# A change to a kernel

A Trainium2 kernel in Tile. Each change is traced through the code before it is run; then its result is given, and at the end why.

## The reference

~~~python
import numpy as np
import jax
import jax.numpy as jnp
def _softmax(x, axis=-1):
    return jax.nn.softmax(x, axis=axis)
def _gelu(x):
    return jax.nn.gelu(x, approximate=True)
def _silu(x):
    return jax.nn.silu(x)
def _sigmoid(x):
    return jax.nn.sigmoid(x)
def _layernorm(x, axis=-1, eps=1e-05):
    m = jnp.mean(x, axis=axis, keepdims=True)
    v = jnp.var(x, axis=axis, keepdims=True)
    return (x - m) / jnp.sqrt(v + eps)
def _scatter_add(tgt, idx, src, axis=0):
    return tgt.at[idx].add(src)
def _segment_sum(src, seg, n):
    return jax.ops.segment_sum(src, seg, n)
kernel_name = 'mk_gnn_resnorm_d1_gnn_r8_658456'
def setup_inputs(seed: int=0):
    np.random.seed(seed)
    _w = jnp.asarray
    def _rec_inputs():
        import jax
        import jax.numpy as jnp
        _gk = jax.random.key(seed)
        x = -0.0005121 + 1.001 * jax.random.normal(jax.random.fold_in(_gk, 1), (12500, 64), jnp.float32)
        src = jax.random.randint(jax.random.fold_in(_gk, 2), (400000,), 0, 12500, jnp.int32)
        dst = jnp.minimum((12500 * jax.random.uniform(jax.random.fold_in(_gk, 3), (400000,)) ** 2.0).astype(jnp.int32), 99999)
        _o = jnp.argsort(dst, stable=True)
        src = src[_o]
        dst = dst[_o]
        edge_attr_64 = -9.77346e-05 + 0.999888 * jax.random.normal(jax.random.fold_in(_gk, 12), (400000, 64), jnp.float32)
        return (x, src, dst, edge_attr_64)
    x, src, dst, edge_attr_64 = _rec_inputs()
    def _L0_gnn_setup():
        import jax, jax.numpy as jnp
        import numpy as np
        N_NODES = 6250
        N_EDGES = 100000
        NDIM_IN = 64
        EDIM = 64
        NDIM_OUT = 64
        key = jax.random.key(seed)
        ks = jax.random.split(key, 8)
        def xav(k, shape):
            fan_in, fan_out = (shape[0], shape[-1])
            std = np.sqrt(2.0) * np.sqrt(2.0 / (fan_in + fan_out))
            return jax.random.normal(k, shape, dtype=jnp.float32) * std
        return {'nfeats': jax.random.normal(ks[0], (N_NODES, NDIM_IN), dtype=jnp.float32), 'efeats': jax.random.normal(ks[1], (N_EDGES, EDIM), dtype=jnp.float32), 'W_ne': xav(ks[2], (NDIM_IN + EDIM, NDIM_OUT)), 'W_attn': xav(ks[3], (2 * NDIM_IN + EDIM, 1)), 'b_attn': jnp.zeros((1,), dtype=jnp.float32), 'W_out': xav(ks[4], (NDIM_IN + NDIM_OUT, NDIM_OUT)), 'src': jax.random.randint(ks[5], (N_EDGES,), 0, N_NODES, dtype=jnp.int64 if jax.config.jax_enable_x64 else jnp.int32), 'dst': jax.random.randint(ks[6], (N_EDGES,), 0, N_NODES, dtype=jnp.int64 if jax.config.jax_enable_x64 else jnp.int32)}
    _L0_gnn_all = _L0_gnn_setup()
    _L0_gnn_in = {k: v for k, v in _L0_gnn_all.items() if k in ('W_ne', 'W_attn', 'b_attn', 'W_out')}
    del _L0_gnn_all
    return {'x': x, 'src': src, 'dst': dst, 'edge_attr_64': edge_attr_64, 'L0_gnn_W_ne': _L0_gnn_in['W_ne'], 'L0_gnn_W_attn': _L0_gnn_in['W_attn'], 'L0_gnn_b_attn': _L0_gnn_in['b_attn'], 'L0_gnn_W_out': _L0_gnn_in['W_out']}
def reference(x, src, dst, edge_attr_64, L0_gnn_W_ne, L0_gnn_W_attn, L0_gnn_b_attn, L0_gnn_W_out):
    import jax
    import jax.numpy as jnp
    def _L0_gnn_ref(nfeats, efeats, W_ne, W_attn, b_attn, W_out, src, dst):
        import jax, jax.numpy as jnp
        import numpy as np
        N_NODES = 6250
        N_EDGES = 100000
        NDIM_IN = 64
        EDIM = 64
        NDIM_OUT = 64
        N = nfeats.shape[0]
        h_src = nfeats[src]
        h_dst = nfeats[dst]
        z_att = jnp.concatenate([h_src, h_dst, efeats], axis=-1)
        e = jax.nn.leaky_relu(z_att @ W_attn + b_attn, negative_slope=0.01)[:, 0]
        m = jnp.concatenate([h_src, efeats], axis=-1) @ W_ne
        emax = jax.ops.segment_max(e, dst, num_segments=N)
        ex = jnp.exp(e - emax[dst])
        denom = jax.ops.segment_sum(ex, dst, num_segments=N)
        alpha = ex / denom[dst]
        z = jax.ops.segment_sum(alpha[:, None] * m, dst, num_segments=N)
        out = jax.nn.relu(jnp.concatenate([nfeats, z], axis=-1) @ W_out)
        return out
    x = _layernorm(x + _L0_gnn_ref(x, edge_attr_64, L0_gnn_W_ne, L0_gnn_W_attn, L0_gnn_b_attn, L0_gnn_W_out, src, dst), axis=-1)
    return x
_drawn_inputs = setup_inputs
def setup_inputs(seed=0):
    import zlib
    import numpy as np
    out = dict(_drawn_inputs(seed))
    spreads = {}
    factors = {}
    for name, (base, spread) in spreads.items():
        noise = np.random.default_rng([zlib.crc32(name.encode()), seed]).standard_normal(out[name].shape)
        drawn = base * np.exp(spread * noise) if base else spread * noise
        out[name] = jnp.asarray(drawn.astype(out[name].dtype))
    for name, factor in factors.items():
        out[name] = (out[name] * factor).astype(out[name].dtype)
    return out
~~~

## The kernel

This version passes the check below. Parts that the changes do not touch are left out, as marked.

~~~python
from contextlib import ExitStack, nullcontext
import concourse.bass as bass
import concourse.tile as tile
from concourse import mybir
from concourse.bass import ds
from concourse.masks import make_identity
from concourse._compat import with_exitstack
F32 = mybir.dt.float32
I32 = mybir.dt.int32
AF = mybir.ActivationFunctionType
OP = mybir.AluOpType
AX = mybir.AxisListType
P = 128
T = 4
GE = P * T
# ... lines 16 to 21 left out
S = 48
BG = 32
BIG = 6
LOWS = 6
SG = 4
BS = 16
DO = BS + 1
# ... lines 29 to 40 stand in the diff
NOD = NODS[-1][1]
DBL = 2
HB = 4
RING = 2048
# ... lines 45 to 52 left out
def sorted_path(ctx, tc, x, dst, idx, edge, w_ne, w_attn, b_attn, w_out, out, flag):
    nc = tc.nc
    N, D = x.shape
    E = edge.shape[0]
    NB = (N + P - 1) // P
    NFULL = N // P
    TAIL = N - NFULL * P
    NG = idx.shape[0]
    REST = E - (NG - 1) * GE
    RP = REST // T
    assert REST == P and NG % BG
    within = "a destination is a node"
    const = ctx.enter_context(tc.tile_pool(name="const", bufs=1))
    dram = ctx.enter_context(tc.tile_pool(name="dram", bufs=1, space=bass.MemoryType.DRAM))
# ... lines 67 to 74 left out
    DG = sum(ROUNDS)
    BD = max(ROUNDS)
    assert DO + BD <= BG
    begins = [sum(ROUNDS[:d]) for d in range(DB + 1)]
    left = NG - DG - sum(sizes)
    while left > 0:
        sizes.insert(0, min(left, BS))
        left -= sizes[0]
    starts = [DG + sum(sizes[:k]) for k in range(len(sizes))]
    def width(g):
        q = min(1.0, (g + 1) / NG)
# ... lines 86 to 91 stand in the diff
    def nodes_of(g):
        return next(n for upto, n in NODS if g < upto)
    def each_of(g):
        return next(n for upto, n in EACHS if g < upto)
# ... lines 96 to 100 left out
    edges_ = sorted({*begins, *(upto for upto, _ in NODS), *(upto for upto, _ in EACHS)})
    spans = list(zip(edges_, edges_[1:]))
# ... lines 103 to 117 left out
    wins = [dram.tile([P, S], F32, name=f"wins{k}") for k in range((NG + P - 1) // P)]
# ... lines 119 to 133 left out
    places = const.tile([P, NB * NOD], I16, name="places")
    nc.gpsimd.iota(places, pattern=[[1, NB * NOD]], base=0, channel_multiplier=0,
                   allow_small_or_imprecise_dtypes=True)
    s_src = const.tile([P, NB], F32, name="s_src")
    low, place = (const.tile([P, T, DG], F32, name=n) for n in ("low", "place"))
    high, slot_ = (const.tile([P, T, DG], BF16, name=n) for n in ("high", "slot_"))
# ... lines 140 to 150 left out
    counts = const.tile([P, NB, ND], F32, name="counts")
# ... lines 152 to 159 left out
    feats = loop.enter_context(tc.tile_pool(name="feats", bufs=ZB))
    tiny = loop.enter_context(tc.tile_pool(name="tiny", bufs=2))
    psum = loop.enter_context(tc.tile_pool(name="psum", bufs=2, space=bass.MemoryType.PSUM))
    def cut(bank, *widths):
        at, out_ = 0, []
        for w in widths:
            out_.append(bank[:, at:at + w])
            at += w
        assert at <= 512
        return out_
    fixed = psum.tile([P, 512], F32, name="fixed", bufs=1)
    slots, w_edge, alpha, win, ysum, scrap = cut(fixed, S, D, T * BG, SG * S, SG * T, 8)
    w_edge = w_edge.unsqueeze(1)
    alpha0 = alpha
    alpha = alpha.rearrange("p (t g) -> p t g", t=T)
    win = win.rearrange("p (g s) -> p g s", g=SG)
    ysum = ysum.rearrange("p (g t) -> p g t", g=SG)
    soft = psum.tile([P, 512], F32, name="soft", bufs=1)
# ... lines 178 to 189 stand in the diff
        for a, b in zip(begins, begins[1:]):
            nc.sync.dma_start(out=srcs[:, a:b], in_=idx[a:b].rearrange("g p c -> p g c"))
        return srcs
    def dense_limits():
        fit = pre.tile([P, 2, DG], F32, name="fit", bufs=1)
        at = 0
        for upto, n in NODS:
            nc.gpsimd.memset(fit[:, 0, at:upto], 1.0 - n)
            nc.gpsimd.memset(fit[:, 1, at:upto], -float(min(FIT, n)))
# ... lines 199 to 205 stand in the diff
        nc.scalar.activation(ends_, srcs[:, :, T:2 * T].rearrange("p g t -> p t g"), AF.Copy)
        nc.vector.tensor_scalar(parted[0], ids_, 7, None, op0=OP.logical_shift_right)
        nc.scalar.activation(high, parted[0], AF.Copy)
        nc.vector.tensor_scalar(parted[1], ids_, P - 1, None, op0=OP.bitwise_and)
        nc.scalar.activation(low, parted[1], AF.Copy)
        def wide(a):
            return a.unsqueeze(1).to_broadcast([P, T, DG])
        nc.vector.tensor_tensor(slot_, ends_, wide(d0b[:, 0:DG]), op=OP.subtract)
        nc.vector.tensor_tensor(ends_, slot_, wide(fit[:, 0]), op=OP.add)
        nc.vector.tensor_reduce(fars[:, NK:NK + 1], ends_, axis=AX.XY, op=OP.max)
        nc.vector.tensor_tensor(place, high, wide(fit[:, 1]), op=OP.mult)
        nc.vector.tensor_tensor(place, place, slot_, op=OP.subtract)
# ... lines 218 to 225 stand in the diff
        srcs = chunks.tile([P, BS, 2 * T], I32, name="srcs", bufs=3)
        last = g0 + G == NG
        if last:
            nc.vector.memset(srcs, 0)
            nc.sync.dma_start(out=srcs[0:RP, G - 1], in_=idx[NG - 1, P - RP:P])
        for a in range(0, G - last, SG if k == 0 else G):
            b = min(a + (SG if k == 0 else G), G - last)
            nc.sync.dma_start(out=srcs[:, a:b], in_=idx[g0 + a:g0 + b].rearrange("g p c -> p g c"))
        return srcs
    def as_floats(k, srcs):
        G = sizes[k]
        nc.scalar.activation(pp[:, :, 0:G], srcs[:, 0:G, T:2 * T].rearrange("p g t -> p t g"), AF.Copy)
    def slots_of(k):
        g0, G = starts[k], sizes[k]
        drel = chunks.tile([P, T, BG], F32, name="drel", bufs=3)
        nc.vector.tensor_tensor(drel[:, :, 0:G], pp[:, :, 0:G],
                                d0b[:, g0:g0 + G].unsqueeze(1).to_broadcast([P, T, G]), op=OP.subtract)
# ... lines 243 to 248 left out
    def in_turn(loads):
        ahead_ = None
        for load in loads:
            if ahead_ is not None:
                tc.add_manual_dep(load.ins, ahead_.name,
                                  mybir.DependencyInfo(mybir.DependencyClass.Sync, mybir.DependencyReason.DATA),
# ... lines 255 to 261 stand in the diff
                                      "(g p t) f -> p g (t f)", p=P, t=T))
                for a in range(0, whole, HALF))
        if whole < n:
            nc.sync.dma_start(out=ze[0:RP, n - 1],
                              in_=edge[E - REST:E, :].rearrange("(p t) f -> p t f", t=T))
        return ze
    issued = []
    def gather(g0, n, srcs, b0, plain):
        zx = feats.tile([P, SG, T, EW + D], F32, name="zx")
        for g in range(n):
            for t in range(T):
                r = RP if g0 + g == NG - 1 else P
                at = srcs[0:r, g0 + g - b0, t:t + 1]
                issued.append(nc.gpsimd.indirect_dma_start(
                    out=zx[0:r, g, t, 1:EW] if plain else zx[0:r, g, t, 0:EW], out_offset=None,
                    in_=x[:, :] if plain else table[:, :],
                    in_offset=bass.IndirectOffsetOnAxis(ap=at, axis=0)).ins)
# ... lines 279 to 284 left out
    def ahead_of(g0, n, b0):
        Sk = widths[starts.index(b0)]
        ze = early.pop(g0) if g0 in early else edges(g0, n)
        wrow = tiny.tile([P, SG, S], F32, name="wrow")[:, :, 0:Sk]
        for k in range(g0 // P, (g0 + n - 1) // P + 1):
            a, b1 = max(g0, k * P), min(g0 + n, (k + 1) * P)
            by = nc.sync if b0 > DG else nc.scalar
            by.dma_start(out=wrow[:, a - g0:b1 - g0, :],
                              in_=wins[k][a - k * P:b1 - k * P, 0:Sk].unsqueeze(0).to_broadcast([P, b1 - a, Sk]))
        fetched[g0] = ze, wrow
    def rows_of(g0, n):
        assert g0 + n < NG or n == 1
        return RP if g0 + n == NG else P
    def scores(g0, n, zx, drel, b0, plain):
# ... lines 299 to 301 left out
        ze, wrow = fetched.pop(g0)
        nc.scalar.activation(win[0:r, 0:n, 0:Sk], wrow[0:r, 0:n, :], AF.Copy)
        nc.scalar.activation(zx[0:r, 0:n, :, EW:EW + D], ze[0:r, 0:n], AF.Copy)
# ... lines 305 to 318 left out
        at = pr[:, :, :, 0:Sk]
# ... lines 320 to 325 left out
    def dense_edges(g0, n, name, by_group):
# ... lines 327 to 334 left out
        else:
            def one(g):
                at = (to[:, g // 2 * 2 * T:(g // 2 * 2 + 2) * T].rearrange("p (t g) f -> p t g f", g=2)[:, :, g % 2, :]
# ... lines 338 to 355 left out
        nc.scalar.activation(flat_, row, AF.Square, bias=p_col)
# ... lines 357 to 365 left out
    def look_rows(g0, n, loads):
        ed, wrow = loads
        many = nodes_of(g0)
        assert many == nodes_of(g0 + n - 1)
        pr = feats.tile([P, SG, T, D], F32, name="pr", bufs=1)
        total = tiny.tile([P, 2, EACH, T], F32, name="total")[:, :, 0:n]
        nc.vector.tensor_tensor(pr[:, 0:n], ed[:, 0:n], w_edge.unsqueeze(1).to_broadcast([P, n, T, D]), op=OP.mult)
        nc.vector.tensor_reduce(total[:, 0], pr[:, 0:n], axis=AX.X, op=OP.add)
        at = pr[:, 0].rearrange("p t f -> p (t f)")[:, 0:n * T * many].rearrange("p (g t n) -> p g t n", g=n, n=many)
        nc.vector.tensor_tensor(at, slots[:, 0:many].unsqueeze(1).unsqueeze(1).to_broadcast([P, n, T, many]),
                                slot_[:, :, g0:g0 + n].rearrange("p t g -> p g t").unsqueeze(3).to_broadcast([P, n, T, many]),
                                op=OP.is_equal)
        nc.vector.tensor_tensor(at, at, wrow[:, 0:n].unsqueeze(2).to_broadcast([P, n, T, many]), op=OP.mult)
        nc.vector.tensor_reduce(total[:, 1], at, axis=AX.X, op=OP.add)
        y0 = kept_at(g0)
        nc.vector.tensor_tensor(y_dense[:, :, y0:y0 + n].rearrange("p t g -> p g t"), total[:, 0], total[:, 1], op=OP.add)
    def look_scores(g, found):
        pr = feats.tile([P, SG, T, D], F32, name="pr", bufs=1)
        hits = pr.rearrange("p g t f -> p (g t f)")[:, 0:T * NB].rearrange("p (t h) -> p t h", t=T)
        nc.vector.tensor_tensor(hits, count_[:, 0:NB].unsqueeze(1).to_broadcast([P, T, NB]),
                                high[:, :, g:g + 1].to_broadcast([P, T, NB]), op=OP.is_equal)
# ... lines 387 to 391 left out
    def dense_counts(g):
        highs, lows = [], []
        wide = NB * min(FIT, nodes_of(g))
        for t in range(T):
            hi = big().rearrange("l p t -> l (p t)")[:, 0:wide]
            nc.scalar.activation(hi, places[:, 0:wide], AF.Square, bias=place[:, t, g:g + 1])
            nc.scalar.activation(hi, hi, AF.Relu, scale=-1.0, bias=1.0)
            lows.append(work.tile([P, P], F32, name="lows", bufs=LOWS))
            nc.vector.tensor_scalar(lows[t], count_, low[:, t, g:g + 1], kept[:, t, kept_at(g):kept_at(g) + 1],
                                    op0=OP.is_equal, op1=OP.mult)
            highs.append(hi)
# ... lines 403 to 415 stand in the diff
            rel[0:1, g:g + 1], engines=(EngineType.DVE,), min_val=0, max_val=ND - nodes_of(g),
            skip_runtime_bounds_check_because=within)
# ... lines 418 to 426 stand in the diff
            skip_runtime_bounds_check_because=within)
        at = counts[:, :, ds(vs[0], 1)]
        nc.vector.tensor_scalar(at, at, fac, None, op0=OP.mult)
    def dense_weights(g0, n):
        many = nodes_of(g0)
        w = tiny.tile([P, T * EACH * NOD], F32, name="wd", bufs=1)[:, 0:T * EACH * many]
        w = w.rearrange("p (t g n) -> p t g n", t=T, n=many)
        for j in range(n):
            nc.vector.tensor_tensor(w[:, :, j], slots[:, 0:many].unsqueeze(1).to_broadcast([P, T, many]),
                                    slot_[:, :, g0 + j:g0 + j + 1].to_broadcast([P, T, many]), op=OP.is_equal)
# ... lines 437 to 439 left out
    def node_of(g):
        _, vs = nc.values_load_multi_w_load_instructions(
            dn[0:1, g:g + 1], engines=(EngineType.DVE,), min_val=0, max_val=DN - 1,
            skip_runtime_bounds_check_because=within)
        return vs[0]
    def edge_products(g0, n, ep, w, bank_):
        many = nodes_of(g0)
        z = bank_[:, T * NB:T * NB + (n + n % 2) * many].rearrange("p (g n) -> p g n", n=many)
        flat_ = ep.rearrange("p a f -> p (a f)")
        for h in range(0, n, 2):
            of = flat_[:, h * T * D:min(h + 2, EACH) * T * D]
# ... lines 451 to 454 left out
            for i, (rows_, cols) in enumerate(steps):
                nc.tensor.matmul(z[:, h:h + 2], rows_, cols, start=(i == 0), stop=(i + 1 == len(steps)), skip_group_check=True)
        return g0, n, z
    def edge_sum(g0, n, z):
        for c in range(n + n % 2):
            of = slice(c % 2 * D, (c % 2 + 1) * D)
            at = acce[of, ds(node_of(g0 + min(c, n - 1)), nodes_of(g0))]
            nc.vector.tensor_tensor(at, at, z[of, c, :], op=OP.add)
    def node_products(g0):
        pairs = psum.tile([P, SG, P], F32, name="pg", bufs=4).rearrange("p a b -> p (a b)")
        for h0 in range(0, NB, HC):
            m = min(HC, NB - h0)
            nc.tensor.matmul(pairs[0:m * ND, 0:m * D], counts[:, h0:h0 + m, :].rearrange("l h n -> l (h n)"),
                             xall[:, h0:h0 + m, 1:EW], start=(h0 == 0), stop=(h0 + m == NB), skip_group_check=True)
# ... lines 469 to 483 left out
    def node_sum(g0, z):
        at = accd[0:D, ds(node_of(g0), ND)]
        nc.vector.tensor_tensor(at, at, z, op=OP.add)
# ... lines 487 to 498 left out
    def neighbours(k, d=None):
        g0, G = starts[k], sizes[k]
# ... lines 501 to 506 left out
        for to, g0, n in rows_:
            for h in range(HQ):
# ... lines 509 to 513 left out
                if n > r0:
                    at = dst[(g0 + r0) * GE + h * P - 1:(g0 + r0) * GE + h * P]
# ... lines 516 to 528 left out
        nc.scalar.activation(same, step, AF.Relu, bias=1.0)
# ... lines 530 to 533 left out
        nc.scalar.activation(mask, pen, AF.Relu, bias=1.0)
# ... lines 535 to 687 left out
    def add_in(g0, n, pg, b0, fac):
        Sk = widths[starts.index(b0)]
        _, vs = nc.values_load_multi_w_load_instructions(
# ... lines 691 to 699 left out
    before = ExitStack()
# ... lines 701 to 733 left out
    nc.sync.dma_start(out=meet, in_=dst[DG * GE - 1:DG * GE + 1].unsqueeze(0))
    sd = pre.tile([P, NB], F32, name="sd", bufs=1)
    NW = len(wins)
    d0p = pre.tile([P, NW], I32, name="d0p", bufs=1)
    wks = [counts.rearrange("p h n -> p (h n)")[:, k * S:(k + 1) * S] for k in range(NW)]
    nc.scalar.activation(w_dst, attn[:, D:2 * D], AF.Copy)
    nc.scalar.activation(w_src, attn[:, 0:D], AF.Copy)
# ... lines 741 to 743 left out
    with before:
        def window(k):
            nc.gpsimd.indirect_dma_start(
                out=wks[k], out_offset=None, in_=sdflat.rearrange("(r s) -> r s", s=S),
                in_offset=bass.IndirectOffsetOnAxis(ap=d0p[:, k:k + 1], axis=1))
        def dots(c0, c1, by, to):
            prod = pre.tile([P, 2 * CB, D], F32, name="prod")
            n = c1 - c0
            nc.vector.tensor_tensor(prod[:, :n, :], xall[:, c0:c1, 1:EW],
                                    by.unsqueeze(1).to_broadcast([P, n, D]), op=OP.mult)
# ... lines 754 to 758 left out
        nc.scalar.dma_start(out=sdflat[NB * P:SD].unsqueeze(0), in_=zero)
        nc.sync.dma_start(out=d0p[:, 0:NW - 1], in_=dst[0:(NW - 1) * P * GE].rearrange("(k p e) -> p k e", p=P, e=GE)[:, :, 0])
        nc.sync.dma_start(out=d0p[0:NG - (NW - 1) * P, NW - 1:NW],
                          in_=dst[(NW - 1) * P * GE:E].rearrange("(e o) -> e o", o=1)[0:E - (NW - 1) * P * GE:GE, :])
        with tc.manual_schedule(engines={EngineType.DVE, EngineType.Pool, EngineType.Activation, EngineType.PE, EngineType.SP}):
            lots0 = [(g0, SG) for g0 in range(DG, DG + sizes[0], SG)]
            ahead = [gather(g0, n, lists[0], DG, True) for g0, n in lots0[:2]]
            for c0 in range(0, NB, CB):
                dots(c0, min(c0 + CB, NB), w_dst, sd[:, c0:min(c0 + CB, NB)])
            nc.vector.tensor_scalar(sd, sd, b_col, None, op0=OP.add)
            psd = psum.tile([P, SG, P], F32, name="pg", bufs=4)[0:NB, 0, :]
            nc.tensor.transpose(psd, sd, ident)
            sdt = pre.tile([NB, P], F32, name="sdt", bufs=1)
# ... lines 772 to 778 stand in the diff
                dots(c0, c1, w_src, xall[:, c0:c1, 0])
                nc.sync.dma_start(
                    out=table[c0 * P:c1 * P, :].rearrange("(b p) f -> p b f", p=P),
                    in_=xall[:, c0:c1, :])
            pwt = psum.tile([P, SG, P], F32, name="pg", bufs=4)
# ... lines 784 to 793 left out
            for g0 in range(0, NG, 3 * P):
                n = min(3 * P, NG - g0)
                pb = psum.tile([P, SG, P], F32, name="pg", bufs=4).rearrange("p k n -> p (k n)")
                nc.tensor.matmul(pb[:, :n], ones_row, d0f[:, g0:g0 + n], start=True, stop=True)
                nc.scalar.activation(d0b[:, g0:g0 + n], pb[:, :n], AF.Copy)
            nc.vector.tensor_scalar(dn, d0f[:, 0:DG + 1], float(DN - 1), None, op0=OP.min)
            relf = pre.tile([1, DG], F32, name="relf", bufs=1)
            at = 0
            for n, many in CHUNKS:
                chunked = [a.rearrange("o (c g) -> o c g", g=n) for a in (relf[:, at:at + n * many], d0f[:, at:at + n * many])]
                nc.vector.tensor_tensor(chunked[0], chunked[1], chunked[1][:, :, 0:1].to_broadcast([1, many, n]), op=OP.subtract)
                at += n * many
            room = pre.tile([1, DG], F32, name="room", bufs=1)
            for a, b in spans:
                nc.vector.memset(room[:, a:b], float(ND - nodes_of(a)))
            over_ = pre.tile([1, DG], F32, name="over_", bufs=1)
            nc.vector.tensor_tensor(over_, relf, room, op=OP.subtract)
            nc.vector.tensor_reduce(fars[0:1, NK + len(spans):NK + len(spans) + 1], over_, axis=AX.X, op=OP.max)
# ... lines 812 to 820 stand in the diff
            parted_row = pre.tile([DG, P, T], I32, name="parted_row", bufs=1)
            nc.vector.tensor_scalar(parted_row, ids[:, :, 0:T], P - 1, None, op0=OP.bitwise_and)
            low_row = pre.tile([DG, P, T], BF16, name="low_row", bufs=1)
            nc.scalar.activation(low_row, parted_row, AF.Copy)
# ... lines 825 to 828 left out
            nc.vector.tensor_tensor(of_next[:, 2:3], of_next[:, 2:3], of_next[:, 3:4], op=OP.is_equal)
# ... lines 830 to 832 left out
            nc.vector.tensor_scalar(earlies[:, NK + 2:NK + 3], d0b[:, DG:DG + 1], -1.0, float(DN - 1), op0=OP.mult, op1=OP.add)
        last_of_front = nc.vector.memset(scrap_row, 0.0).ins
    work = loop.enter_context(tc.tile_pool(name="work", bufs=2))
# ... lines 836 to 838 left out
    def late_of(k):
        nc.vector.tensor_scalar(lates[:, k:k + 1], d0b[:, starts[k] + sizes[k] - 1:starts[k] + sizes[k]],
                                float(S - RING - zeroed[-1] * P), None, op0=OP.add)
    def raised():
# ... lines 843 to 848 left out
        pbad = psum.tile([P, SG, P], F32, name="pg", bufs=4)[0:1, 0, 0:4]
# ... lines 850 to 872 left out
    def x_part(c0, xtt, po, opens):
        for j in range(0, size_of(c0), 2):
            nc.tensor.matmul(po[:, j:j + 2, :], xtt[:, j // 2, :], twice, start=opens and j == 0, stop=False,
                             skip_group_check=True)
# ... lines 877 to 884 left out
    def behind_front(c0, po):
        unwrap(c0)
        for j in range(size_of(c0)):
            nc.tensor.matmul(po[:, j, :], sums_of(c0, j), both, start=False, stop=True,
                             skip_group_check=True)
        return c0, po
    def finish2(c0, xtt):
# ... lines 892 to 895 left out
        for j in range(n):
            nc.tensor.matmul(po[:, j, :], sums_of(c0, j), both, start=False, stop=bool(c0), skip_group_check=True)
            if not c0:
                nc.tensor.matmul(po[:, j, :], acce[:, j * P:(j + 1) * P], edge_both, start=False, stop=True,
                                 skip_group_check=True)
# ... lines 901 to 934 left out
    due = [[] for _ in sizes]
    k = 0
    for c0 in (DBL, *range(NBC, NB, NBC)):
        share = min(1.0, (c0 + size_of(c0)) * P / N) ** 0.5
        need = E * share + LATE * (E * share * (1.0 - share)) ** 0.5 + GE / 4
        while k + 1 < len(sizes) and starts[k + 1] * GE < need:
            k += 1
        due[k].append(c0)
    with loop:
        carry = None
        done = []
        lots = [[(g0, min(SG, b0 + G - g0)) for g0 in range(b0, b0 + G, SG)] for b0, G in zip(starts, sizes)]
# ... lines 947 to 951 left out
        def add_up(most=SG * BG):
            while sums and most:
# ... lines 954 to 960 left out
        def some_products():
            if later:
                k, g0, n, zx, w, b0, fac, g, pg = later[0]
                pg = bank(k) if pg is None else pg
                upto = min(n, g + SG // 2)
                products(k, pg, zx, w, range(g, upto), n=n if g == 0 else None)
                later[0][7:] = [upto, pg]
                if upto == n:
                    later.pop(0)
                    behind.append((g0, n, pg, b0, fac))
        looks, counting, open_counts = list(range(DG)), [], []
# ... lines 972 to 980 stand in the diff
            for n in range(4):
                next(steps)
                between_(n)
            try:
                next(steps)
                assert False
            except StopIteration as end:
                return end.value
        with tc.manual_schedule(engines={EngineType.PE, EngineType.DVE, EngineType.Activation, EngineType.SP, EngineType.Pool}):
            ready, turns = {}, []
            resting, batch_looks, batch_counts = None, [], []
            for k in range(2):
                as_floats(k, lists[k])
# ... lines 994 to 1000 stand in the diff
            for k, G in enumerate(sizes):
                b0 = starts[k]
                final = k + 1 == len(sizes)
                srcs, drel = lists.pop(k), ready.pop(k)
                more = k + 2 < len(sizes)
                if more:
# ... lines 1007 to 1013 stand in the diff
                    resting = at_rest.pop(0) if at_rest and joined is None and len(alike(list(counting))) == len(counting) else None
                    assert resting is None or resting + 1 < DB or cleaned[-1] >= 2 * NBC
                if k + 1 < len(sizes):
# ... lines 1017 to 1020 left out
                for i, (g0, n) in enumerate(lots[k]):
                    if g0 in follows:
                        ahead_of(*follows[g0])
                    if k and i == 0 and batch_looks:
                        loads = look_loads(batch_looks[0], len(batch_looks))
                        rows_ahead = [look_row(batch_looks[0])]
# ... lines 1027 to 1033 stand in the diff
                    if i == 0:
                        if chunk_of is not None:
                            opened = node_products(chunk_of)
                        if edges_of or batch_looks or chunk_of is not None:
# ... lines 1038 to 1040 left out
                    parts.append((g0, n, tiles[i], hot))
                    if k and i == 1 and (batch_looks or batch_counts or joined is not None):
                        add_up()
                    if k and i < min(2, len(batch_looks)):
                        turns.append(look_turn(rows_ahead.pop(0)))
                        if i + 1 < len(batch_looks):
                            rows_ahead.append(look_row(batch_looks[i + 1]))
                    if k and i == 1 and batch_looks:
                        seen.append((batch_looks[0], look_products(turns.pop(0), shared)))
                    if k == 1 and i == 1:
# ... lines 1051 to 1058 stand in the diff
                        finish3(*open_)
                        open_ = None
                    if i == 0:
                        about = lines_of(*about)
                        if turned_x:
                            ready_x, turned_x = finish1(*turned_x), None
                        if due[k] and not final:
                            nc.vector.tensor_scalar(earlies[:, k:k + 1], d0b[:, starts[k + 1]:starts[k + 1] + 1],
                                                    -float((due[k][-1] + size_of(due[k][-1])) * P), None, op0=OP.add)
# ... lines 1068 to 1072 left out
                    if resolved_at is not None and not looks and not counting and not batch_counts and k >= resolved_at + 1:
# ... lines 1074 to 1080 left out
                    if final and i == 1:
                        assert block0 == ()
# ... lines 1083 to 1086 left out
                        assert NB - NBC // 2 <= c0 < NB
                        x1 = finish1(*finish0(c0))
                        fronts.append(front(*x1, pps[:, 3 * P:512].rearrange("p (j d) -> p j d", d=D), False))
                node_z = None
                def dense_step(n):
# ... lines 1092 to 1099 left out
                    if n in (0, 3):
                        while open_counts:
                            dense_sum(*open_counts.pop(0))
                    if n > 1 and behind:
                        sums.append(behind.pop(0))
                    add_up(1)
                    for _ in range(2 if n == 0 else 1):
# ... lines 1107 to 1114 left out
                    if n + 1 < len(batch_looks):
                        if n:
                            turns.append(look_turn(rows_ahead.pop(0)))
                            if n + 2 < len(batch_looks):
# ... lines 1119 to 1125 stand in the diff
                    at = node_of(fac_at[0])
                    for a1 in (accd[:, ds(at, 1)], acce[:, ds(at, 1)]):
                        nc.vector.tensor_scalar(a1, a1, fac_d, None, op0=OP.mult)
                    fac_d = None
                if joined is not None:
                    d, dense_carry = joined, carry_d
                    nc.scalar.activation(kept[:, :, kept_at(begins[d]):kept_at(begins[d]) + ROUNDS[d]], alpha[:, :, DO:DO + ROUNDS[d]], AF.Copy)
                    if joint is not None:
                        assert fac_d is None
# ... lines 1135 to 1138 left out
                while later:
# ... lines 1140 to 1143 left out
                assert not seen and (not final or not open_counts)
                sums.extend(behind)
                behind.clear()
                if final:
                    for i, (g0, n, zx, w) in enumerate(lasts):
                        pg = bank(k)
                        products(k, pg, zx, w, range(n), rows_of(g0, n), n)
                        sums.append((g0, n, pg, b0, fac if i == 0 else None))
# ... lines 1152 to 1154 left out
                if batch_counts:
                    edges_of = (batch_counts[0], len(batch_counts), rows_again,
                                dense_weights(batch_counts[0], len(batch_counts)))
                    if batch_counts[-1] + 1 in chunk_ends:
                        chunk_of = batch_counts[-1] + 1 - chunk_ends[batch_counts[-1] + 1]
# ... lines 1160 to 1162 left out
                if done and ready_x:
                    assert done.pop(0) == ready_x[0]
# ... lines 1165 to 1189 left out
def general_path(ctx, tc, x, dst, idx, edge, w_ne, w_attn, b_attn, w_out, out):
    nc = tc.nc
    N, D = x.shape
    E = edge.shape[0]
    NB = (N + P - 1) // P
    NFULL = N // P
    TAIL = N - NFULL * P
    NG = idx.shape[0]
# ... lines 1198 to 1200 left out
    const = ctx.enter_context(tc.tile_pool(name="const", bufs=1))
    dram = ctx.enter_context(tc.tile_pool(name="dram", bufs=1, space=bass.MemoryType.DRAM))
# ... lines 1203 to 1234 left out
    with tc.tile_pool(name="pre", bufs=2) as pre:
# ... lines 1236 to 1262 left out
    with tc.tile_pool(name="rng", bufs=1) as rng, \
            tc.tile_pool(name="rngp", bufs=1, space=bass.MemoryType.PSUM) as rngp:
# ... lines 1265 to 1288 left out
        hi = rng.tile([P, 1], F32, name="hi")
        nc.vector.tensor_scalar(lo, part, float(P), None, op0=OP.mult)
# ... lines 1291 to 1296 left out
        nc.vector.tensor_scalar(met, pmin, hi, None, op0=OP.is_le)
# ... lines 1298 to 1331 left out
    work = ctx.enter_context(tc.tile_pool(name="work", bufs=2))
    tiny = ctx.enter_context(tc.tile_pool(name="tiny", bufs=4))
# ... lines 1334 to 1369 left out
        nc.scalar.activation(pen, pd, AF.Abs, bias=negslot, scale=FAR)
# ... lines 1371 to 1379 left out
    def maxima(b, pd, pen, psc):
# ... lines 1381 to 1391 left out
        bias = tiny.tile([P, 3], F32, name="bias")
        nc.vector.tensor_scalar(bias, sb, top, None, op0=OP.subtract)
        nc.vector.tensor_copy(sb[:, 2:3], top)
        nc.scalar.activation(pd, m, AF.Exp, bias=bias[:, 0:1])
        low = work.tile([P, T, P], F32, name="low")
        nc.scalar.activation(low, m, AF.Exp, bias=bias[:, 1:2], scale=SLOPE)
# ... lines 1398 to 1417 left out
    with tc.tile_pool(name="psum", bufs=2, space=bass.MemoryType.PSUM) as psum:
# ... lines 1419 to 1446 left out
    with tc.tile_pool(name="fin", bufs=2) as fin, \
            tc.tile_pool(name="finp", bufs=2, space=bass.MemoryType.PSUM) as finp:
# ... lines 1449 to 1537 left out
def kernel(x, src, dst, edge_attr_64, L0_gnn_W_ne, L0_gnn_W_attn, L0_gnn_b_attn, L0_gnn_W_out):
# ... lines 1539 to 1554 left out
    for name, a in arrays.items():
        a = np.ascontiguousarray(a)
        maps[f"in_{name}_dram"] = a
        args.append(nc.dram_tensor(f"in_{name}_dram", a.shape, mybir.dt.from_np(a.dtype),
                                   kind="ExternalInput").ap())
    args.append(nc.dram_tensor("out_0_dram", arrays["x"].shape, F32, kind="ExternalOutput").ap())
# ... lines 1561 to 1564 left out
~~~

## The check

Each version is built for the chip and then run in the instruction-level simulator with its race detector on. The run must end, and the outputs must be finite and agree with the reference within bounds. A version can fail by a data race, a semaphore race, a deadlock, NaN or inf, wrong values, a read of memory that it has not written, or a refusal by the build. The simulator fills memory that was never written with NaN and refuses most reads of bytes that still belong to an earlier tile. Tile gives a tile its slot at its first write; tiles of one tag take their slots in the order in which the code first writes them, while other ready work may be reordered; a deadlock over slots is found when the kernel is built. The race detector takes semaphore waits and drains, with what follows from them, as order. Queue order serves between TensorE's matmuls and transposes, except in the row-tile case below; on another engine it does not order a compute instruction's write after an earlier compute instruction's read, whatever the distance. It also counts as data races, when nothing orders them, two engines on one PSUM bank and 32-partition quadrant, reads included; two matmuls from different row tiles of one tiling mode into one bank and quadrant; and two Pool instructions in which different Q7 cores both read or both write the same 16 partitions, the cores being counted from each operand's start partition. A wait on an engine's compute instruction covers its earlier compute instructions. Most reads of SBUF or PSUM bytes last written under another tensor's name are refused, padding included.

## Change 1, to the kernel above

~~~diff
--- before.py
+++ after.py
@@ -29,12 +29,12 @@
 HQ = 4
 EW = 65
 ZB = 8
-ROUNDS = (12, 12, 12, 12, 12, 12, 12, 12, 8)
+ROUNDS = (12, 12, 12, 12, 12, 12, 12, 12, 12, 12)
 DB = len(ROUNDS)
-EACHS = ((104, 3),)
-EACH = EACHS[0][1]
-CHUNKS = ((36, 1), (12, 2), (6, 1), (9, 1), (6, 4), (5, 1))
-NODS = ((18, 2), (36, 3), (60, 4), (87, 5), (104, 6))
+EACHS = ((84, 4), (120, 3))
+EACH = max(n for _, n in EACHS)
+CHUNKS = ((36, 1), (12, 2), (8, 3), (6, 6))
+NODS = ((16, 2), (36, 3), (60, 4), (87, 5), (108, 6), (120, 7))
 FIT = 5
 ND = 32
 HC = 4
@@ -86,6 +86,7 @@
         return min(S, int(42 * q + 7) // 4 * 4)
     widths = [width(b0 + G) for b0, G in zip(starts, sizes)]
     NK = len(sizes)
+    SOON = (starts[1] - 1) // P + 1
     chunk_sizes = [n for n, many in CHUNKS for _ in range(many)]
     chunk_ends = {sum(chunk_sizes[:c + 1]): n for c, n in enumerate(chunk_sizes)}
     assert HC * ND == P and HC * D <= 512 and sum(chunk_sizes) == DG == NODS[-1][0]
@@ -178,12 +179,12 @@
     yraw, ev, scan1, scan2 = cut(soft, T * BG, P, P, P)
     yraw = yraw.rearrange("p (t g) -> p t g", t=T)
     lines = psum.tile([P, 512], F32, name="lines", bufs=1)
-    ends, ini, pp, w_src = cut(lines, 2 * P, 8, T * BS, D)
+    ends, ini, pp, w_src, seventh = cut(lines, 2 * P, 8, T * BS, D, NB)
     pp = pp.rearrange("p (t g) -> p t g", t=T)
     ends = ends[0:1].rearrange("o (k i) -> o k i", k=2)
     pps = psum.tile([P, 512], F32, name="pps", bufs=1)
     pens, sixth, count_ = cut(pps, 2 * P, P, P)
-    sixth, w_dst = sixth[:, 0:NB], sixth[:, 0:D]
+    more_nodes, w_dst = (sixth[:, 0:NB], seventh), sixth[:, 0:D]
     pens = pens[0:1].rearrange("o (k i) -> o k i", k=2)
     def dense_list():
         srcs = pre.tile([P, DG, 2 * T], I32, name="dense_srcs", bufs=1)
@@ -199,7 +200,7 @@
             at = upto
         return fit
     def dense_places(srcs, fit):
-        assert max(n for _, n in NODS) <= FIT + 1
+        assert max(n for _, n in NODS) <= FIT + len(more_nodes)
         ids_ = srcs[:, :, 0:T].rearrange("p g t -> p t g")
         parted = [pre.tile([P, T, DG], I32, name="parted") for _ in range(2)]
         ends_ = pre.tile([P, T, DG], F32, name="ends_", bufs=1)
@@ -218,8 +219,9 @@
         for a, b in spans:
             if nodes_of(a) > FIT:
                 moved = pre.tile([P, T, b - a], F32, name="moved", bufs=1)
-                nc.vector.tensor_scalar(moved, high[:, :, a:b], FIT - 1.0, -float(FIT * (NB - 1)), op0=OP.mult, op1=OP.add)
-                nc.vector.scalar_tensor_tensor(moved, slot_[:, :, a:b], float(FIT), moved, op0=OP.is_equal, op1=OP.mult)
+                nc.vector.tensor_scalar(moved, slot_[:, :, a:b], 1.0 - NB, None, op0=OP.mult)
+                nc.vector.scalar_tensor_tensor(moved, high[:, :, a:b], FIT - 1.0, moved, op0=OP.mult, op1=OP.add)
+                nc.vector.scalar_tensor_tensor(moved, slot_[:, :, a:b], FIT - 0.5, moved, op0=OP.is_ge, op1=OP.mult)
                 nc.vector.tensor_tensor(place[:, :, a:b], place[:, :, a:b], moved, op=OP.add)
     def listed(k):
         g0, G = starts[k], sizes[k]
@@ -255,7 +257,7 @@
                                   reason="one large load in flight")
             ahead_ = load.ins
     def edges(g0, n):
-        ze = feats.tile([P, SG, T, D], F32, name="ze", bufs=3)
+        ze = feats.tile([P, SG, T, D], F32, name="ze", bufs=2)
         whole = min(n, NG - 1 - g0)
         in_turn(nc.sync.dma_start(out=ze[:, a:min(a + HALF, whole)].rearrange("p g t f -> p g (t f)"),
                                   in_=edge[(g0 + a) * GE:(g0 + min(a + HALF, whole)) * GE, :].rearrange(
@@ -403,13 +405,14 @@
         to = psum.tile([P, SG, P], F32, name="pg", bufs=4).rearrange("p a b -> p (a b)")[:, 0:wide]
         for t in range(T):
             nc.tensor.matmul(to, lows[t], highs[t], start=(t == 0), stop=(t == T - 1))
-        if nodes_of(g) > FIT:
+        for j in range(nodes_of(g) - FIT):
+            at = wide + j * NB
             hi = big().rearrange("l p t -> l (p t)")[:, 0:T * NB].rearrange("l (t h) -> l t h", t=T)
             for t in range(T):
-                nc.scalar.activation(hi[:, t], places[:, wide:wide + NB], AF.Square, bias=place[:, t, g:g + 1])
+                nc.scalar.activation(hi[:, t], places[:, at:at + NB], AF.Square, bias=place[:, t, g:g + 1])
             nc.scalar.activation(hi, hi, AF.Relu, scale=-1.0, bias=1.0)
             for t in range(T):
-                nc.tensor.matmul(sixth, lows[t], hi[:, t], start=(t == 0), stop=(t == T - 1), skip_group_check=True)
+                nc.tensor.matmul(more_nodes[j], lows[t], hi[:, t], start=(t == 0), stop=(t == T - 1), skip_group_check=True)
         return g, to
     def dense_sum(g, to):
         _, vs = nc.values_load_multi_w_load_instructions(
@@ -418,9 +421,9 @@
         n = min(FIT, nodes_of(g))
         at = counts[:, :, ds(vs[0], n)]
         nc.vector.tensor_tensor(at, at, to.rearrange("p (h n) -> p h n", n=n), op=OP.add)
-        if nodes_of(g) > FIT:
-            at = counts[:, :, ds(vs[0] + FIT, 1)]
-            nc.vector.tensor_tensor(at, at, sixth.unsqueeze(2), op=OP.add)
+        for j in range(nodes_of(g) - FIT):
+            at = counts[:, :, ds(vs[0] + FIT + j, 1)]
+            nc.vector.tensor_tensor(at, at, more_nodes[j].unsqueeze(2), op=OP.add)
     def dense_keep(g, fac):
         _, vs = nc.values_load_multi_w_load_instructions(
             rel[0:1, g:g + 1], engines=(EngineType.DVE,), min_val=0, max_val=ND - nodes_of(g),
@@ -772,7 +775,7 @@
             nc.vector.tensor_copy(sdt, psd)
             nc.scalar.dma_start(out=sdflat[0:NB * P].rearrange("(b p) -> b p", p=P), in_=sdt)
             neighbours(0)
-            for g0, n in lots0[:3]:
+            for g0, n in lots0[:2]:
                 early[g0] = edges(g0, n)
             for c0 in range(0, NB, 2 * CB):
                 c1 = min(c0 + 2 * CB, NB)
@@ -812,9 +815,10 @@
             nc.vector.tensor_tensor(relf, relf, room, op=OP.min)
             nc.vector.tensor_scalar(rel, relf, 0.0, None, op0=OP.max)
             nc.vector.tensor_scalar(d0i, d0i, RING - 1, None, op0=OP.bitwise_and)
-            window(0)
+            for k in range(SOON):
+                window(k)
             ahead += [gather(g0, n, lists[0], DG, True) for g0, n in lots0[2:]]
-            for k in range(1, NW):
+            for k in range(SOON, NW):
                 window(k)
             nc.scalar.activation(s_src, xall[:, :, 0], AF.Copy)
             nc.scalar.activation(count_, places[:, 0:P], AF.Copy)
@@ -972,9 +976,9 @@
         seen, dense_carry, resolved_at, at_rest = [], None, None, []
         joined = None
         loads = rows_again = None
-        def alike(todo):
+        def alike(todo, ends_=chunk_ends):
             n = 0
-            while n < min(each_of(todo[0]) if todo else 0, len(todo)) and not (n and todo[n] in edges_) and not (n and todo[n] in chunk_ends):
+            while n < min(each_of(todo[0]) if todo else 0, len(todo)) and not (n and todo[n] in edges_) and not (n and todo[n] in ends_):
                 n += 1
             return [todo.pop(0) for _ in range(n)]
         def drawn(steps, between_):
@@ -994,7 +998,8 @@
                 ready[k] = slots_of(k)
             about = between(0)
             at_ends(*about)
-            nc.scalar.dma_start(out=wins[0], in_=wks[0])
+            for k in range(SOON):
+                nc.scalar.dma_start(out=wins[k], in_=wks[k])
             ahead_of(*flat[0])
             turned_x, ready_x, open_ = finish0(DBL), None, None
             block0 = edges_of = chunk_of = opened = fac_d = summed = shared = None
@@ -1007,7 +1012,7 @@
                     lists[k + 2] = listed(k + 2)
                 if k:
                     joined = resting
-                    batch_looks = alike(looks)
+                    batch_looks = alike(looks, ())
                     batch_counts = alike(counting)
                     if batch_looks and batch_looks[-1] + 1 in begins:
                         at_rest.append(round_of(batch_looks[-1]))
@@ -1027,7 +1032,7 @@
                     if joined is not None and i == 0:
                         nc.scalar.activation(yraw[:, :, DO:DO + ROUNDS[joined]], y_dense[:, :, kept_at(begins[joined]):kept_at(begins[joined]) + ROUNDS[joined]], AF.Copy)
                     if k == 0 and i == len(lots[k]) - 1:
-                        for j in range(1, NW):
+                        for j in range(SOON, NW):
                             m = min(P, NG - j * P)
                             nc.sync.dma_start(out=wins[j][0:m, :], in_=wks[j][0:m])
                     hot = scores(g0, n, tiles[i], drel, b0, k == 0)
@@ -1051,8 +1056,9 @@
                         nc.vector.memset(counts, 0.0)
                     if k and i == 2 and batch_looks:
                         look_rows(batch_looks[0], len(batch_looks), loads)
-                    if k and i == 1 and batch_counts:
-                        open_counts.append(dense_counts(batch_counts[0]))
+                    if k and i in (1, 2):
+                        for g in batch_counts[i - 1:i] if i == 1 or len(batch_counts) > 3 else ():
+                            open_counts.append(dense_counts(g))
                     if i == 3 and batch_counts:
                         rows_again = dense_edges(batch_counts[0], len(batch_counts), "ep", False)
                     if open_ and i == (0 if final or chunk_of is not None else 1):
@@ -1119,7 +1125,7 @@
                                 rows_ahead.append(look_row(batch_looks[n + 2]))
                         seen.append((batch_looks[n + 1], look_products(turns.pop(0), spare())))
                     if n > 1:
-                        for g in batch_counts[1:2] if n == 2 else batch_counts[2:]:
+                        for g in batch_counts[-2:-1] if n == 2 and len(batch_counts) > 2 else batch_counts[1:][-1:] if n == 3 else ():
                             open_counts.append(dense_counts(g))
                 fac, joint, carry, carry_d = drawn(softmax(k, about, carry, joined, dense_carry if joined is not None else None), dense_step)
                 if fac_d is not None and k > fac_at[1]:
~~~

### Trace

1. The hunks, in order.
 - Constants: ROUNDS ten 12s (DG 104 to 120), EACHS (84,4),(120,3), EACH 3 to 4, new CHUNKS, NODS up to 7 (NOD 7).
 - `SOON`: how many `wins` tiles are made early.
 - PSUM: `seventh` (NB columns) in bank `lines`; `more_nodes` pairs it with `sixth` in `pps`.
 - `dense_places`: limit FIT + 2, new `moved` arithmetic.
 - `edges`: tag `ze` bufs 3 to 2; front loads `lots0[:2]`.
 - `dense_counts`, `dense_sum`: loops over nodes beyond FIT.
 - `window` calls and `wins` stores split at SOON.
 - `alike` takes its end set; looks ignore chunk ends.
 - `dense_counts` calls: slots i=1, i=2, n=2, n=3.

2. Constants. ROUNDS sum to 120; CHUNKS 36+24+24+36 = 120; NODS ends at 120. The assert `sum(chunk_sizes) == DG == NODS[-1][0]` holds. `DO + BD` = 17+12 = 29, at most 32. NG = 782, REST = 128. The remainder put in `sizes` changes by 16 = BS, so `sizes[0]` is unchanged and there is one batch fewer. This closes.

3. Do the new data ranges fit? dst is 12500·u², so edge e lies near node 12500·(e/400000)². Group 119 runs from node 290.0 to 294.9, so 6 or 7 nodes. Chunk 76..84 spans 118 to 144; chunk 114..120 spans 266 to 295. The last group of a chunk starts at about 22 to 24, within ND minus 5 to 7. The limits match the data, and `rel` is clipped with min and max against `room`.

4. Do dense nodes leave the area of block 0? DBL = 2 gives 256 nodes if `size_of(0)` is DBL, and dense work now ends near 295 where it ended near 221. `acce[:, j * P:(j + 1) * P]` is added only for `not c0`. The width DN, `sums_of` and `finish2`'s start are left out. `dn` is clipped to DN-1, and `earlies[:, NK + 2:NK + 3]` holds DN-1 minus the first streaming node, a guard that looks tied to `flag`. Too small a DN would be likely to send the run to `general_path`. The printed lines show no loss, but this is the main open point.

5. PSUM widths. `cut(lines, 2 * P, 8, T * BS, D, NB)`: 256+8+64+64+98 = 490, at most 512. `more_nodes[1]` is [P, 98], one bank. A `start=True` there clears the written-bits of bank `lines` but not data, as the Trainium skill's PSUM page states. The four matmuls stand together in PE order, so only a group left open in `lines` around them would suffer; none is printed. `pp` and `ends` keep their data. Tile serialises engines on the same bank of one tile. VectorE takes one PSUM tensor input in `at + more_nodes[j]`, since `counts` is SBUF. Legal.

6. `moved`. Place must be -(5h+s) for s below 5 and -(sNB+h) for s = 5, 6. The delta is 4h - s(NB-1). New code: slot·(1-NB), then high·4 added, then masked by slot ≥ 4.5. For s = 5 this equals the old formula; for s = 6 the bias matches `at = wide + NB` plus h. `places` has NB·7 columns, so index 6·98+97 = 685 stays inside 686. `moved` is written before each read. Closed.

7. Are the `sixth`/`seventh` buffers overwritten while open? Two counts are open together when i=1 and i=2 both run, which needs `len(batch_counts) > 3`. Batches of 4 exist only below group 84, where nodes_of is at most 5, so `range(nodes_of(g) - FIT)` is empty. From 87 on, batches hold 3: index 0 at i=1, summed at n=0; index 1 at n=2, summed at n=3; index 2 after that sum. The last stays open beyond the softmax, as the old `[2:]` left it for batches of 3. The sum before the next batch must stand in left-out lines, since `node_products(chunk_of)` at the next i=0 needs complete counts.

8. Coverage. Length 4: 0, 1, then `[-2:-1]` = 2, then `[1:][-1:]` = 3. Length 3: 0, 1, 2. Length 2: 0, then 1 at n=3. Length 1: 0 only. Every group is counted once.

9. Slots of `pg` (4). With 4 counts, two `pg` tiles are open from i=1/i=2 to n=0; `shared` may hold one and `opened` one: four in all. At i=1 `add_up()` drains earlier sums. Whether a fifth is first written before a release depends on `finish1` and lines 1038 to 1058, partly left out. A deadlock is possible, not shown.

10. Look steps with four rows: turns 0 and 1 at i=0, 1; row 2 turned at n=1, row 3 at n=2; `seen` gets its last entry at n=2, leaving n=3 to drain it before `assert not seen`. Batches cannot cross NODS or round edges, because `edges_` still stops them; chunk ends do not matter to looks.

11. Odd batches with EACH = 4. For n = 3, h = 2, `min(h + 2, EACH)` now takes 512 columns where it took 256. Does this read group 3 of `ep`, unwritten? `edge_sum` reads z columns 2 and 3 with `min(c, n - 1)`, so the lone group is split by t over both halves; `steps`, and the rest of `one(g)`, are left out. A branch on n reads only the first 256 columns; a branch on EACH would be wrong. `n + n % 2` shows that oddness is handled by n. Not settled.

12. `ze` with two slots. Front loads take both. At i=0 the second is popped; at i=1 `edges` for lot 2 waits for lot 0, whose readers, `zx[...] ... ze[0:r, 0:n]` on ScalarE among them, are already written. Later one is in use and one ahead. No cycle, given `ahead_of(*flat[0])` preloads one lot only.

13. `wins`. Batch 0 covers groups 120 to starts[1]-1; SOON = 2 whenever sizes[0] is 9 or more. Both windows precede the remaining gathers on Pool, and ScalarE stores both before `ahead_of(*flat[0])`. With sizes[0] from 5 to 8 the look-ahead to batch 1 would read `wins[1]` before its store; the initial `sizes` are left out. `wks` lies in `counts`, first cleared at k=1. Closed for SOON = 2.

14. Space: `ze` returns 4096 B per partition; low, place, high, slot_ add 768 B, `dense_srcs` 512 B in `pre`, `places` 196 B, `wd` 160 B; an `ed` growth of about 1 KiB a buffer is plausible. The total cannot be formed.

15. Weighing: arithmetic, coverage, bank widths and window order all close. The riskiest new access is `more_nodes[j]` with several counts open, closed by `len(batch_counts) > 3` together with EACHS and NODS. What remains (odd batches, `pg` slots, DN) sits in left-out lines and shows no printed failure. The forecast is a pass with real doubt.

Verdict before the run: it passes the check (chance of passing: 66 in 100).

### Result

The version passed the check.

## Why change 1 passed

A near version produced NaN or inf:

~~~text
NonfiniteError: wins1_88 has 6144 nan elements, 100%
~~~

From that version to this one:

~~~diff
--- before.py
+++ after.py
@@ -87,4 +87,5 @@
     widths = [width(b0 + G) for b0, G in zip(starts, sizes)]
     NK = len(sizes)
+    SOON = (starts[1] - 1) // P + 1
     chunk_sizes = [n for n, many in CHUNKS for _ in range(many)]
     chunk_ends = {sum(chunk_sizes[:c + 1]): n for c, n in enumerate(chunk_sizes)}
@@ -775,5 +776,5 @@
             nc.scalar.dma_start(out=sdflat[0:NB * P].rearrange("(b p) -> b p", p=P), in_=sdt)
             neighbours(0)
-            for g0, n in lots0[:3]:
+            for g0, n in lots0[:2]:
                 early[g0] = edges(g0, n)
             for c0 in range(0, NB, 2 * CB):
@@ -815,7 +816,8 @@
             nc.vector.tensor_scalar(rel, relf, 0.0, None, op0=OP.max)
             nc.vector.tensor_scalar(d0i, d0i, RING - 1, None, op0=OP.bitwise_and)
-            window(0)
+            for k in range(SOON):
+                window(k)
             ahead += [gather(g0, n, lists[0], DG, True) for g0, n in lots0[2:]]
-            for k in range(1, NW):
+            for k in range(SOON, NW):
                 window(k)
             nc.scalar.activation(s_src, xall[:, :, 0], AF.Copy)
@@ -997,5 +999,6 @@
             about = between(0)
             at_ends(*about)
-            nc.scalar.dma_start(out=wins[0], in_=wks[0])
+            for k in range(SOON):
+                nc.scalar.dma_start(out=wins[k], in_=wks[k])
             ahead_of(*flat[0])
             turned_x, ready_x, open_ = finish0(DBL), None, None
@@ -1030,5 +1033,5 @@
                         nc.scalar.activation(yraw[:, :, DO:DO + ROUNDS[joined]], y_dense[:, :, kept_at(begins[joined]):kept_at(begins[joined]) + ROUNDS[joined]], AF.Copy)
                     if k == 0 and i == len(lots[k]) - 1:
-                        for j in range(1, NW):
+                        for j in range(SOON, NW):
                             m = min(P, NG - j * P)
                             nc.sync.dma_start(out=wins[j][0:m, :], in_=wks[j][0:m])
~~~

The easiest place to break was the window rows in DRAM. DG moved from 104 to 120, so group 128, the first row of `wins[1]`, now falls inside batch 0 when sizes[0] is at least 9. `ahead_of` reads `wins[k]` for `k = g0 // P`. It runs under `if g0 in follows:`, before the block `if k == 0 and i == len(lots[k]) - 1`, which in the near version stored `wins[1]`. Tile can order a read only after a write that the code has already made.

The near version fails accordingly, with "wins1_88 has 6144 nan elements, 100%": the tile was not yet written. The message names the tile; that the reader is the look-ahead load of `wrow` is likely.

The passing version computes `SOON = (starts[1] - 1) // P + 1`, gathers those windows before the later gathers, and stores them ahead of `ahead_of(*flat[0])`.

The older kernel had the same late store. With at most BS = 16 groups in batch 0, and four more looked ahead, it reached group 123 at most, all in `wins[0]`. The deciding rule, no read of unwritten memory, comes from the check and the message; the order comes from the code.

On a chip. No chip run of this version is shown, and a pass in the simulator leaves that open.

The trace in hindsight. Step 13 decided it: it found that batch 0 reaches `wins[1]` and that both stores precede the first look-ahead. The last step instead called `more_nodes[j]` the riskiest access.

Step 3 is false in "The last group of a chunk starts at about 22 to 24": over all chunks the expected offset runs from about 17.7 (84 to 90) to 25.1 (0 to 36), still inside the limits. Its "so 6 or 7 nodes" does not follow either: 290.0 to 294.9 touches 5 nodes, a span of 4.9 touches 5 or 6 wherever it lies, and 7 takes the spread of the draw.

Steps 4, 9 and 11 rested on left-out lines, as did step 13 for sizes[0]. The pass settles, for these inputs in the simulator, the doubts over the `pg` slots and over an unwritten read in odd batches.

To carry over. When a change moves the boundary at which a prefetched loop starts, recompute which tile of a split buffer each look-ahead reads, and check that its store stands earlier in the code.
